# A change to a kernel

A Trainium2 kernel in raw Bass. Each change is traced through the code before it is run; then its result is given, and at the end why.

## The inputs

The reference program's inputs, by name, type and shape:

~~~text
x: float32 [4, 1024, 256]
ctx_1024: float32 [4, 77, 256]
mask_BxS2_bk0: bool [4, 77]
L0_attn_W_logA: float32 [16, 1, 16]
L0_attn_b_logA: float32 [16, 1]
L0_attn_W_XBC: float32 [16, 144, 16]
L0_attn_b_XBC: float32 [16, 144]
L0_attn_W_gate: float32 [16, 16, 16]
L0_attn_b_gate: float32 [16, 16]
L0_attn_W_out: float32 [256, 256]
L0_attn_b_out: float32 [256]
L0_xattn_q_w: float32 [256, 256]
L0_xattn_q_b: float32 [256]
L0_xattn_kv_w: float32 [256, 512]
L0_xattn_kv_b: float32 [512]
L0_xattn_proj_w: float32 [256, 256]
L0_xattn_proj_b: float32 [256]
L0_ffn_W1: float32 [256, 1024]
L0_ffn_b1: float32 [1024]
L0_ffn_W2: float32 [1024, 256]
L0_ffn_b2: float32 [256]
~~~

## The kernel

This version passes the check below. Parts that the changes do not touch are left out, as marked.

~~~python
from contextlib import ExitStack
import numpy as np
import concourse.bass as bass
from concourse import mybir
F = mybir.dt.float32
R = mybir.dt.float32r
U8 = mybir.dt.uint8
ALU = mybir.AluOpType
ACT = mybir.ActivationFunctionType
AX = mybir.AxisListType.X
B, T, D, H, CH, NS, S = 4, 1024, 256, 16, 16, 64, 77
NT = B * T // 128
GT = 2
NG = NT // GT
TPB = T // 128
WT = 162
NEG = -1.0e30
EPS = 1e-5
SCALE = 0.25
HS = H * S
NBLK = 10
GW = 128 * GT
DMA = 16
# ... lines 24 to 27 left out
def pv_blocks():
    for a in range(2):
        for k in range(3):
            for q in range(4):
                p = 2 * q + a
                m, end = 2 * S * p // 128 + k, (2 * S * (p + 1) - 1) // 128
# ... lines 34 to 36 left out
def v_blocks():
    for j, (p, m, _, _) in enumerate(PV):
        for h in (2 * p, 2 * p + 1):
            r0, r1 = max(S * h, 128 * m), min(S * h + S, 128 * m + blk_rows(m))
# ... lines 41 to 45 left out
def is_group(g):
    return 0 <= g < NG
def first(n):
    return n % TPB == 0
def final(n):
    return n % TPB == TPB - 1
def not_first(n):
    return n - n // TPB if n >= 0 else 0
def not_final(n):
    return n + 1 - (n + 1) // TPB if n >= 0 else 0
def cols(n):
    return slice(128 * (n % GT), 128 * (n % GT) + 128)
def halves(ap):
    return ap.rearrange("p (a b) -> p a b", a=2)
class Waits:
    def __init__(self, eng):
        self.eng, self.passed = eng, {}
    def wait_ge(self, sem, val):
        if val > self.passed.get(sem.name, 0):
            self.passed[sem.name] = val
            self.eng.wait_ge(sem, val)
class Banks:
    def __init__(self, banks):
        self.banks, self.n, self.over = banks, 0, [None] * len(banks)
    def take(self, pe, sem, val):
# ... lines 71 to 74 left out
        self.over[k] = (sem, val)
        return self.banks[k]
def build(nc, a, out):
    ctx = ExitStack()
    with ctx:
        def sb(name, shape, dt=F):
            return ctx.enter_context(nc.sbuf_tensor(name, shape, dt))
        def sem(name):
            return ctx.enter_context(nc.semaphore("s_" + name))
        psum = [ctx.enter_context(nc.psum_tensor(f"bank{i}", [128, 512], F)) for i in range(8)]
# ... lines 85 to 88 left out
        tokb = sb("tokb", [128, 2 * WT], R)
        onesr = sb("onesr", [128, 128], R)
        negb = sb("negb", [128, 1])
        negl = sb("negl", [128, 1])
        wg = sb("wg", [128, 2, 128])
        gbc = sb("gbc", [128, 2])
        ident = sb("ident", [128, 128])
        tri = sb("tri", [128, 128])
        ind = sb("ind", [128, 2, 128], R)
        wout = sb("wout", [128, 2, 256])
        qw = sb("qw", [128, 2, 256])
# ... lines 100 to 106 stand in the diff
        par = sb("par", [128, 2])
        bo = sb("bo", [128, 256])
        bp = sb("bp", [128, 256])
# ... lines 110 to 116 stand in the diff
        mcol = sb("mcol", [S, B], U8)
        xT = sb("xT", [128, 3, 2, GW])
        Bc = sb("Bc", [128, 2, 8, GW])
# ... lines 120 to 126 stand in the diff
        ec = sb("ec", [128, 2, 256])
        Xd = sb("Xd", [128, 2, 256])
        St = sb("St", [128, 2, 2, 4, 32])
        ST = sb("ST", [128, 2, 128])
# ... lines 131 to 150 stand in the diff
        indraw = E[:, 0, 1, 0:2, :]
        ctxT = P[:, 0, 0:2 * B * S].rearrange("p (a s) -> p a s", a=2)
        bv = P[0:S, 1, 0:256]
        one_s = P[0:S, 1, 256:256 + S]
        mrow = sb("mrow", [128, B * S], U8)
        vt = x2[0:S, :, :].rearrange("p a b -> p (a b)")[:, 0:B * 256].rearrange("p (b h c) -> p b h c", b=B, h=H)
        ld_x, ld_tok, ld_bc, ld_cst, ld_gate, ld_rb = (
            [sem(f"ld_xT{i}") for i in range(3)], sem("ld_tok"), sem("ld_bc"), sem("ld_cst"), sem("ld_gate"), sem("ld_rb"))
        ld_w, ld_w1, ld_b, ld_kv, ld_xr = sem("ld_w"), sem("ld_w1"), sem("ld_b"), sem("ld_kv"), (sem("ld_xr0"), sem("ld_xr1"))
# ... lines 160 to 167 stand in the diff
        bc_mm, bc_silu, gate_mm = sem("bc_mm"), sem("bc_silu"), sem("gate_mm")
        cum_mm, cum_hi, cum_lo, ec_mm, ec_exp = sem("cum_mm"), sem("cum_hi"), sem("cum_lo"), sem("ec_mm"), sem("ec")
        diff_mm, g_mm, decay_exp, causal, ag, y_mm = (
            sem("diff_mm"), sem("g_mm"), sem("decay_exp"), sem("causal"), sem("ag"), sem("y_mm"))
        inter_mm, y_dec, y_sum, y_gate = sem("inter_mm"), sem("y_dec"), sem("y_sum"), sem("y_gate")
        xd, state_mm, state, sT_mm, state_T = sem("xd"), sem("state_mm"), sem("state"), sem("sT_mm"), sem("state_T")
        x_bias, wout_mm, x1T_pe, x1T, x1b = sem("x_bias"), sem("wout_mm"), sem("x1T_pe"), sem("x1T"), sem("x1b")
        q_mm, q_T = sem("q_mm"), sem("q_T")
        s_mm, s_max, s_sub, p_exp, p_sum, p_rcp, p_norm = (
            sem("s_mm"), sem("s_max"), sem("s_sub"), sem("p_exp"), sem("p_sum"), sem("p_rcp"), sem("p_norm"))
# ... lines 178 to 184 stand in the diff
        b_tok, b_bc, b_gate, b_cum, b_ec, b_diff, b_g, b_y, b_inter = {}, {}, {}, {}, {}, {}, {}, {}, {}
        b_state, b_sT, b_wout, b_x1T, b_q, b_s, b_pT, b_pv = {}, {}, {}, {}, {}, {}, {}, {}
        b_proj, b_x2T, b_ffn1, b_ffn2, b_kv = {}, {}, {}, {}, {}
        block = ctx.enter_context(nc.Block())
        @block.tensor
        def _(eng):
            pe = Waits(eng)
            def tok(n):
                if not is_tile(n):
                    return
                g = n // GT
# ... lines 196 to 199 left out
                for q in range(4):
                    r = slice(32 * q, 32 * q + 2)
                    eng.matmul(b_tok[n, q][:, 0:2 * WT], onesr[r, :], tokb[r, :], start=True, stop=False)
                pe.wait_ge(ld_tok, 3 * DMA)
                pe.wait_ge(ld_x[g % 3], DMA * (g // 3 + 1))
                for h in range(2):
                    for q in range(4):
                        r = slice(32 * q, 32 * q + 32)
                        i = eng.matmul(b_tok[n, q][:, WT * h:WT * h + WT], xT[r, g % 3, h, cols(n)], wtok[r, h, :],
# ... lines 209 to 211 left out
            def bc(g, kind):
                if not is_group(g):
# ... lines 214 to 219 left out
                for h in range(2):
                    for q in range(4):
                        r = slice(32 * q, 32 * q + 32)
                        i = eng.matmul(b_bc[k, q][:, GW * h:GW * h + GW], wbc[r, h, kind, :], xT[r, g % 3, h, :],
# ... lines 224 to 226 left out
            def gate(n):
                if not is_tile(n):
                    return
                g = n // GT
                bk = b_gate[n] = banks.take(pe, y_gate, n + 1)
                pe.wait_ge(ld_gate, 3 * DMA)
                for h in range(2):
                    i = eng.matmul(bk[:, 128 * h:128 * h + 128], wg[:, h, :], xT[:, g % 3, h, cols(n)],
                                   start=True, stop=True)
                i.then_inc(gate_mm, 1)
            def cum(n):
                if not is_tile(n):
                    return
# ... lines 240 to 246 stand in the diff
                bk = b_ec[n] = banks.take(pe, ec_exp, not_first(n))
                pe.wait_ge(ind_r, 1)
                pe.wait_ge(cum_lo, n + 1)
                for h in range(2):
                    i = eng.matmul(bk[:, 128 * h:128 * h + 128], ind[:, h, :], DL[:, n % 2, :], start=True, stop=True)
                i.then_inc(ec_mm, 1)
            def diff(n, u):
                if not is_tile(n):
                    return
                for r in range(2):
# ... lines 257 to 263 left out
            def gmat(n, u):
                if not is_tile(n):
                    return
                g = n // GT
# ... lines 268 to 270 left out
                for q in range(4):
                    for r in range(2):
                        k = slice(64 * r, 64 * r + 64)
                        i = eng.matmul(b_g[n, u, r][:, 128 * q:128 * q + 128], Bc[k, g % 2, 2 * q + u, cols(n)],
                                       Cc[k, g % 2, 2 * q + u, cols(n)], start=True, stop=True)
# ... lines 276 to 290 left out
            def inter(n):
                if not is_tile(n) or first(n):
                    return
                g = n // GT
# ... lines 295 to 297 left out
                for h in range(2):
                    for q in range(4):
                        i = eng.matmul(bk[32 * q:32 * q + 32, 128 * h:128 * h + 128], St[:, (n - 1) % 2, h, q, :],
                                       Cc[:, g % 2, 2 * q + h, cols(n)], start=True, stop=True, skip_group_check=True)
# ... lines 302 to 313 left out
                i.then_inc(state_mm, 1)
            def state_turn(n):
                if not is_tile(n) or final(n):
                    return
                bk = b_sT[n] = banks.take(pe, state_T, 2 * not_final(n))
                pe.wait_ge(state, not_final(n))
                for h in range(2):
                    i = eng.transpose(bk[:, 128 * h:128 * h + 128], ST[:, h, :], ident[:, :])
                i.then_inc(sT_mm, 1)
            def out_proj(n):
# ... lines 324 to 330 stand in the diff
                                   start=k == 0, stop=k == 1)
                i.then_inc(wout_mm, 1)
            def x1_turn(n):
                if not is_tile(n):
                    return
                bk = b_x1T[n] = banks.take(pe, x1T, n + 1)
                pe.wait_ge(ln_out[0], n + 1)
                for k in range(2):
                    i = eng.transpose(bk[:, 128 * k:128 * k + 128], x1[:, n % 4, 128 * k:128 * k + 128], ident[:, :])
                i.then_inc(x1T_pe, 1)
            def query(n):
                if not is_tile(n):
                    return
                bk = b_q[n] = banks.take(pe, q_T, 2 * n + 2)
                pe.wait_ge(x1T, n + 1)
# ... lines 346 to 352 stand in the diff
                    return
                for q in range(4):
# ... lines 355 to 368 stand in the diff
            def p_turn(n):
                if not is_tile(n):
                    return
                pe.wait_ge(p_norm, 4 * (n + 1))
                for j in range(3):
                    m0, m1 = 4 * j, min(4 * j + 4, NBLK)
                    bk = b_pT[n, j] = banks.take(pe, *((pT_dve, n + 1) if j == 1 else (pT_act, 2 * n + 1 + j // 2)))
                    for m in range(m0, m1):
                        w = blk_rows(m)
                        i = eng.transpose(bk[0:w, 128 * (m - m0):128 * (m - m0) + 128], P[:, n % 2, 128 * m:128 * m + w],
                                          ident[:, :])
                    i.then_inc(pT_mm, 1)
            def pv(n):
                if not is_tile(n):
                    return
                bk = b_pv[n] = banks.take(pe, o_T, n + 1)
                pe.wait_ge(v_stack, V_STACKS * DMA)
                pe.wait_ge(pT_act, 2 * n + 2)
                pe.wait_ge(pT_dve, n + 1)
                for j, (p, m, begin, end) in enumerate(PV):
                    w, q, h = blk_rows(m), p // 2, p % 2
                    i = eng.matmul(bk[32 * q:32 * q + 32, 128 * h:128 * h + 128], vb[0:w, n // TPB, j, :], PT[0:w, m, :],
                                   start=begin and h == 0, stop=end, skip_group_check=True)
                i.then_inc(pv_mm, 1)
            def attn_proj(n):
                if not is_tile(n):
                    return
# ... lines 396 to 402 stand in the diff
                    return
                bk = b_x2T[n] = banks.take(pe, u_lo, n + 1)
                pe.wait_ge(ln_out[1], n + 1)
                for k in range(2):
                    i = eng.transpose(bk[:, 128 * k:128 * k + 128], x2[:, n % 5, 128 * k:128 * k + 128], ident[:, :])
                i.then_inc(x2T_pe, 1)
# ... lines 409 to 415 stand in the diff
                    for k, (wm, um) in enumerate(((w1h, uh), (w1h, uh), (w1l, uh), (w1l, uh), (w1h, ul), (w1h, ul))):
                        i = eng.matmul(bk[:, 0:GW], wm[:, k % 2, 128 * m:128 * m + 128], um[:, k % 2, :],
                                       start=k == 0, stop=k == 5)
                    i.then_inc(ffn1_mm, 1)
            def ffn2(n):
# ... lines 421 to 429 stand in the diff
                pe.wait_ge(kv_one, 1)
                pe.wait_ge(kv_valid, 1)
                eng.matmul(bk[0:S, 0:B], one_s, valid[:, :], start=True, stop=True).then_inc(n_valid, 1)
                pe.wait_ge(ld_kv, 7 * DMA)
                for m in range(2):
                    bk = b_kv["k", m] = banks.take(pe, k_diag, 2 * m + 2)
                    for k in range(2):
                        i = eng.matmul(bk[:, 0:B * S], kvw[:, k, 128 * m:128 * m + 128], ctxT[:, k, :],
                                       start=k == 0, stop=k == 1)
                    i.then_inc(k_mm, 1)
                for b in range(B):
                    bk = b_kv["v", b] = banks.take(pe, v_bias, b + 1)
                    for k in range(2):
                        i = eng.matmul(bk[0:S, 0:256], ctxT[:, k, b * S:(b + 1) * S], kvw[:, k, 256:512],
                                       start=k == 0, stop=k == 1)
                    i.then_inc(v_mm, 1)
            for t in SLOTS:
                odd = t % 2
# ... lines 448 to 454 left out
                if odd:
# ... lines 456 to 460 left out
                bc((t + 2) // 2, odd)
# ... lines 462 to 465 left out
                if not odd:
# ... lines 467 to 476 left out
                if odd:
# ... lines 478 to 482 left out
        def _(eng):
# ... lines 484 to 499 left out
            def bc(g, kind):
                if not is_group(g):
                    return
                k, dst = 2 * g + kind, (Cc if kind else Bc)
                act.wait_ge(ld_bc, 2 * DMA)
                act.wait_ge(g_mm, 4 * GT * (g - 1))
                act.wait_ge(inter_mm, not_first(GT * (g - 1) - 1))
                for q in range(4):
                    act.wait_ge(bc_mm, 4 * k + q + 1)
                    for h in range(2):
                        p = 2 * q + h
                        eng.activation(dst[:, g % 2, p, :], b_bc[k, q][:, GW * h:GW * h + GW], ACT.Silu,
                                       bias=bbc[:, kind, p:p + 1]).then_inc(bc_silu, 1)
            def cum_top(n):
# ... lines 514 to 517 left out
                act.wait_ge(cum_mm, n + 1)
                eng.copy(DL[:, n % 2, :], b_cum[n][:, 0:128]).then_inc(cum_hi, 1)
# ... lines 520 to 536 left out
                                   ACT.Exp).then_inc(decay_exp, 1)
            def state_turn(n):
                if not is_tile(n) or final(n):
                    return
                act.wait_ge(s_zero, 1)
                act.wait_ge(inter_mm, not_first(n - 1))
                act.wait_ge(sT_mm, not_final(n))
                for r in range(2):
                    k, c = slice(64 * r, 64 * r + 64), slice(16 * r, 16 * r + 16)
                    eng.copy(St[k, n % 2, :, :, c],
                             b_sT[n][k, 0:256].rearrange("p (a q c) -> p a q c", a=2, c=32)[:, :, :, c]).then_inc(state_T, 1)
# ... lines 548 to 564 stand in the diff
                    return
                act.wait_ge(s_sub, 4 * n + 4)
                eng.activation(P[:, n % 2, :], P[:, n % 2, :], ACT.Exp, scale=SCALE).then_inc(p_exp, 1)
            def p_turn(n):
                if not is_tile(n):
                    return
                w = blk_rows(9)
                act.wait_ge(v_mm, B)
                act.wait_ge(pv_mm, n)
                act.wait_ge(pT_mm, 3 * n + 1)
                eng.copy(PT[:, 0:4, :], b_pT[n, 0][:, :].rearrange("p (a b) -> p a b", b=128)).then_inc(pT_act, 1)
                act.wait_ge(pT_mm, 3 * n + 3)
                eng.copy(PT[:, 8, :], b_pT[n, 2][:, 0:128])
                eng.copy(PT[0:w, 9, :], b_pT[n, 2][0:w, 128:256]).then_inc(pT_act, 1)
# ... lines 579 to 587 stand in the diff
                act.wait_ge(ffn1_mm, 8 * (n // GT))
                act.wait_ge(x2T_pe, n + 1)
                eng.copy(uh[:, :, cols(n)], halves(b_x2T[n][:, 0:256])).then_inc(u_hi, 1)
# ... lines 591 to 601 stand in the diff
                tok(t + 2)
                x1_turn(t - 2)
                if odd:
                    u_top(t - 5)
                    u_top(t - 4)
                else:
                    hidden((t - 6) // 2, range(0, 3))
                bc((t + 2) // 2, odd)
                query(t - 2)
                cum_top(t + 2)
                p_turn(t - 3)
                if not odd:
# ... lines 614 to 619 left out
                if not odd:
                    hidden((t - 6) // 2, range(6, 8))
        @block.vector
        def _(eng):
            dve = Waits(eng)
            def start():
                eng.memset(onesr[:, :].bitcast(F), 1.0).then_inc(ones, 1)
                dve.wait_ge(ld_tok, 3 * DMA)
                eng.tensor_copy(tokb[:, :], tokraw).then_inc(tokb_hi, 1)
                dve.wait_ge(tokb_hi, 1)
                eng.scalar_tensor_tensor(out=tokb[:, :], in0=tokb[:, :].bitcast(F), scalar=negb[:, 0:1], in1=tokraw,
                                         op0=ALU.mult, op1=ALU.add).then_inc(tokb_lo, 1)
                eng.memset(Xt[:, :, :, :], 0.0).then_inc(x_zero, 1)
            def start_rows():
                dve.wait_ge(ld_rb, 2 * DMA)
# ... lines 635 to 654 stand in the diff
                dve.wait_ge(n_valid, 1)
                eng.reciprocal(nval[:, :], bk[0:S, 0:B]).then_inc(v_norm, 1)
                dve.wait_ge(v_norm, 1)
                eng.tensor_tensor(nval[:, :], bk[0:S, 0:B], nval[:, :], ALU.mult).then_inc(v_norm, 1)
                dve.wait_ge(v_norm, 2)
                eng.tensor_tensor(valid[:, :], valid[:, :], nval[:, :], ALU.mult).then_inc(v_norm, 1)
                for m in range(2):
                    dve.wait_ge(k_mm, m + 1)
                    for r in range(2):
                        eng.tensor_scalar(kbd[:, :, m, r, :], b_kv["k", m][:, 0:B * S].rearrange("p (b s) -> p b s", s=S),
                                          kbc[:, m:m + 1], par[:, r:r + 1], ALU.add, ALU.mult).then_inc(k_diag, 1)
                for b in range(B):
                    dve.wait_ge(v_mm, b + 1)
                    eng.tensor_tensor(vt[:, b, :, :], b_kv["v", b][0:S, 0:256].rearrange("p (h c) -> p h c", c=16),
                                      bv[:, :].rearrange("p (h c) -> p h c", c=16), ALU.add).then_inc(v_bias, 1)
                dve.wait_ge(v_norm, 3)
                for b in range(B):
                    dve.wait_ge(v_bias, b + 1)
                    eng.tensor_scalar(vt[:, b, :, :], vt[:, b, :, :], valid[:, b:b + 1], None,
                                      ALU.mult).then_inc(v_ready, 1)
            def log_a(n):
# ... lines 676 to 685 stand in the diff
                if not is_tile(n):
                    return
                dve.wait_ge(ld_gate, 3 * DMA)
                dve.wait_ge(cum_hi, n + 1)
                eng.scalar_tensor_tensor(out=DL[:, n % 2, :], in0=DL[:, n % 2, :].bitcast(F), scalar=negl[:, 0:1],
                                         in1=b_cum[n][:, 0:128], op0=ALU.mult, op1=ALU.add).then_inc(cum_lo, 1)
            def a_times_g(n, u):
                if not is_tile(n):
                    return
                h = 2 * n + u
# ... lines 696 to 749 left out
            def norm_out(k, n, r):
                s_ = st[:, k, n % 2, :]
                dve.wait_ge(ln_rstd[k], n + 1)
                eng.tensor_scalar(r, r, s_[:, 6:7], s_[:, 9:10], ALU.subtract, ALU.mult).then_inc(ln_out[k], 1)
# ... lines 754 to 763 left out
            def ln2_stats(n):
# ... lines 765 to 768 left out
                dve.wait_ge(proj_mm, n + 1)
# ... lines 770 to 773 left out
            def ln3_stats(n):
# ... lines 775 to 778 left out
                dve.wait_ge(ffn2_mm, n + 1)
# ... lines 780 to 783 left out
            def soft_sub(n, qs):
# ... lines 785 to 787 left out
                for q in qs:
                    v = b_s[n, q][:, 0:4 * S].rearrange("p (h s) -> p h s", s=S)
                    m_ = mx[:, n % 2, 4 * q:4 * q + 4]
                    dve.wait_ge(s_mm, 4 * n + q + 1)
                    eng.tensor_reduce(m_, v, AX, ALU.max).then_inc(s_max, 1)
                    dve.wait_ge(s_max, 4 * n + q + 1)
                    eng.tensor_tensor(P[:, n % 2, 4 * S * q:4 * S * q + 4 * S].rearrange("p (h s) -> p h s", s=S), v,
                                      m_.unsqueeze(2).to_broadcast([128, 4, S]), ALU.subtract).then_inc(s_sub, 1)
            def soft_sum(n):
# ... lines 797 to 800 left out
                eng.tensor_reduce(rc[:, n % 2, :], P[:, n % 2, :].rearrange("p (h s) -> p h s", s=S), AX,
# ... lines 802 to 804 left out
            def p_turn(n):
                if not is_tile(n):
                    return
                dve.wait_ge(v_mm, B)
                dve.wait_ge(pv_mm, n)
                dve.wait_ge(pT_mm, 3 * n + 2)
                eng.tensor_copy(PT[:, 4:8, :], b_pT[n, 1][:, :].rearrange("p (a b) -> p a b", b=128)).then_inc(pT_dve, 1)
            def u_rest(n):
                if not is_tile(n):
                    return
                dve.wait_ge(ffn1_mm, 8 * (n // GT))
# ... lines 816 to 821 stand in the diff
                log_a(t + 2)
                a_times_g(t, 0)
                y_decay(t)
                y_out(t - 1)
                if odd:
                    u_rest(t - 5)
                    u_rest(t - 4)
                    ln3_stats(t - 7)
                if t == -2:
                    start_rows()
                cum_rest(t + 2)
                ln1_stats(t - 1)
                if odd:
# ... lines 835 to 840 stand in the diff
                soft_sub(t - 2, range(0, 2))
                a_times_g(t, 1)
                soft_sub(t - 2, range(2, 4))
                state_add(t)
                soft_sum(t - 2)
                if odd:
                    ln3_stats(t - 6)
                ln2_stats(t - 3)
# ... lines 849 to 856 stand in the diff
            def x_resid(n):
                if not is_tile(n):
                    return
                pool.wait_ge(ld_b, 5 * DMA)
                pool.wait_ge(ld_xr[n % 2], DMA * (n // 2 + 1))
                eng.tensor_tensor(xr[:, n % 2, :], xr[:, n % 2, :], bo[:, :], ALU.add).then_inc(x_bias, 1)
            def decay(n, u):
                if not is_tile(n):
                    return
                h = 2 * n + u
                pool.wait_ge(decay_exp, 2 * h + 2)
                if not final(n):
                    pool.wait_ge(tok_silu, 4 * n + 4)
                    pool.wait_ge(state_mm, not_final(n - 2))
                    eng.tensor_tensor(
                        Xd[:, n % 2, :].rearrange("p (q a r c) -> p q a r c", q=4, a=2, r=2)[:, :, u, :, :],
                        Xt[:, n % 4, :, :].rearrange("p (q a) (k c) -> p q a k c", a=2, c=16)[:, :, u, 0:3:2, :],
                        E[:, h % 4, :, :, 127].rearrange("p r q -> p q r").unsqueeze(3).to_broadcast([128, 4, 2, 16]),
# ... lines 875 to 898 left out
            def x2_bias(n):
                if not is_tile(n):
                    return
                pool.wait_ge(x2T_pe, n + 1)
                eng.tensor_tensor(x2[:, n % 5, :], x2[:, n % 5, :], b2[:, :], ALU.add).then_inc(x2b, 1)
            def soft_norm(n, js):
                if not is_tile(n):
                    return
                pool.wait_ge(p_rcp, n + 1)
                for j in js:
# ... lines 909 to 919 stand in the diff
                    x2_bias(t - 5)
                    x2_bias(t - 4)
                    ln3_rstd(t - 7)
# ... lines 923 to 928 stand in the diff
        @block.sync
        def _(eng):
            sp = Waits(eng)
            def load_x(g):
                if not is_group(g) or g < 2:
                    return
                sp.wait_ge(tok_mm, 4 * GT * (g - 2))
                sp.wait_ge(gate_mm, GT * (g - 2))
                sp.wait_ge(bc_mm, 8 * (g - 2))
                eng.dma_start(xT[:, g % 3, :, :], a["xT"][:, :, GW * g:GW * g + GW]).then_inc(ld_x[g % 3], DMA)
            def start():
                eng.dma_start(wtok[:, :, :], a["wtok"]).then_inc(ld_tok, DMA)
# ... lines 941 to 947 stand in the diff
                eng.dma_start(ident[:, :], a["ident"]).then_inc(ld_cst, DMA)
                eng.dma_start(mhalf[:, :], a["mhalf"]).then_inc(ld_cst, DMA)
                eng.dma_start(wg[:, :, :], a["wg"]).then_inc(ld_gate, DMA)
                eng.dma_start(gbc[:, :], a["gb"]).then_inc(ld_gate, DMA)
                eng.dma_start(negl[:, :], a["negl"]).then_inc(ld_gate, DMA)
                eng.dma_start(rbraw, a["rb"]).then_inc(ld_rb, DMA)
                eng.dma_start(indraw, a["ind"]).then_inc(ld_rb, DMA)
                eng.dma_start(xT[:, 1, :, :], a["xT"][:, :, GW:2 * GW]).then_inc(ld_x[1], DMA)
# ... lines 956 to 964 stand in the diff
                                  (mcol[:, :], "mcol"), (mrow[:, :], "mrow")):
                    eng.dma_start(dst, a[name]).then_inc(ld_kv, DMA)
            def stack_v():
                sp.wait_ge(v_zero, 1)
                sp.wait_ge(v_ready, B)
                for j, m, h, r0, r1 in v_blocks():
                    eng.dma_start(vb[r0 - 128 * m:r1 - 128 * m, :, j, 16 * (h % 2):16 * (h % 2) + 16],
                                  vt[r0 - S * h:r1 - S * h, :, h, :]).then_inc(v_stack, DMA)
            def load_resid(n):
                if not is_tile(n):
                    return
                sp.wait_ge(ln_add[0], n - 1)
                eng.dma_start(xr[:, n % 2, :], a["x"][128 * n:128 * n + 128, :]).then_inc(ld_xr[n % 2], DMA)
            def rows(n):
                if not is_tile(n):
                    return
                sp.wait_ge(rb_init, 2)
                sp.wait_ge(diff_mm, 4 * (n - 1))
                sp.wait_ge(cum_lo, n + 1)
                for k in range(4):
                    eng.dma_start(RB[32 * k + 8:32 * k + 10, n % 2, :].rearrange("p (h t) -> p h t", h=4).bitcast(F),
                                  DL[32 * k:32 * k + 8, n % 2, :].bitcast(F)).then_inc(cum_rows[n % 2], DMA)
            def store_out(n):
                if not is_tile(n):
                    return
                sp.wait_ge(ln_out[2], n + 1)
                eng.dma_start(out[128 * n:128 * n + 128, :], res[:, n % 2, :]).then_inc(store[n % 2], DMA)
            start()
            for t in SLOTS:
                odd = t % 2
# ... lines 995 to 1000 stand in the diff
                if not odd:
# ... lines 1002 to 1007 stand in the diff
           L0_attn_W_gate, L0_attn_b_gate, L0_attn_W_out, L0_attn_b_out, L0_xattn_q_w, L0_xattn_q_b,
           L0_xattn_kv_w, L0_xattn_kv_b, L0_xattn_proj_w, L0_xattn_proj_b, L0_ffn_W1, L0_ffn_b1,
           L0_ffn_W2, L0_ffn_b2):
    import concourse.bacc as _bacc
    from concourse.bass_utils import run_bass_kernel_spmd as _run
    f = np.float32
    A = np.asarray
    def kmajor(w):
        return w.reshape(-1, 128, w.shape[1]).transpose(1, 0, 2)
    def col(v):
        return v.reshape(-1, 128).T
    def rows(v, n):
        return np.broadcast_to(A(v), (n, A(v).shape[0]))
    xf = A(x).reshape(B * T, D)
    kvw, kvb = A(L0_xattn_kv_w), A(L0_xattn_kv_b)
    mask = A(mask_BxS2_bk0)
    wx, bx, wl, bl = A(L0_attn_W_XBC), A(L0_attn_b_XBC), A(L0_attn_W_logA), A(L0_attn_b_logA)
    gw = A(L0_attn_W_gate)
    order = np.array([16 * (2 * (2 * q + h) + r) + c for h in range(2) for q in range(4) for r in range(2)
                      for c in range(16)])
    wtok = np.zeros((128, 2, WT), f)
    tokb = np.zeros((128, 2 * WT), f)
    wbc = np.zeros((128, 2, 2, 128), f)
    bbc = np.zeros((128, 2, 8), f)
# ... lines 1032 to 1045 stand in the diff
        for h in range(2):
            for r in range(2):
                n = 2 * (2 * q + h) + r
                i = slice(32 * q + 16 * r, 32 * q + 16 * r + 16)
                par[i, r] = 1.0
                wtok[i, h, 64 * r:64 * r + 64] = wx[n, 16:80].T
                wtok[i, h, 128 + 16 * r:144 + 16 * r] = wx[n, 0:16].T
                wtok[i, h, 160 + r] = wl[n, 0]
                for k in range(2):
                    tokb[32 * q + k, WT * h + 64 * r:WT * h + 64 * r + 64] = bx[n, 16:80]
                    tokb[32 * q + k, WT * h + 128 + 16 * r:WT * h + 144 + 16 * r] = bx[n, 0:16]
# ... lines 1057 to 1061 left out
    idx = np.arange(128)
    arrays = {
        "x": xf,
        "xT": xf.T[order].reshape(2, 128, B * T).transpose(1, 0, 2),
        "wtok": wtok, "tokb": tokb, "negb": negb, "wbc": wbc, "bbc": bbc, "wg": wg, "negl": negl,
        "la": la, "rb": rb.reshape(128, 512), "ind": ind, "par": par,
        "ident": np.eye(128, dtype=f), "tri": (idx[:, None] <= idx[None, :]).astype(f),
        "mhalf": np.full((128, 1), -0.5, f),
        "wout": kmajor(A(L0_attn_W_out).T[order]), "pw": kmajor(A(L0_xattn_proj_w)[order]),
        "qw": kmajor(A(L0_xattn_q_w)[:, order]),
        "kvw": kmajor(np.concatenate([kvw[:, 0:256][:, order], kvw[:, 256:512]], 1)),
        "w1": kmajor(A(L0_ffn_W1)), "w2": kmajor(A(L0_ffn_W2)),
# ... lines 1074 to 1076 left out
        "bv": rows(kvb[256:512], S),
        "ctxT": A(ctx_1024).reshape(B * S, D).T.reshape(2, 128, B * S).transpose(1, 0, 2),
        "mcol": mask.T, "mrow": np.broadcast_to(mask.reshape(1, B * S), (128, B * S)),
# ... lines 1080 to 1082 left out
    for name, v in arrays.items():
        v = np.ascontiguousarray(v)
        maps[f"in_{name}"] = v
        aps[name] = nc.dram_tensor(f"in_{name}", v.shape, mybir.dt.from_np(v.dtype), kind="ExternalInput").ap()
    out = nc.dram_tensor("out_0", (B * T, D), F, kind="ExternalOutput").ap()
    build(nc, aps, out)
    r = _run(nc, [maps], core_ids=[0])
    return r.results[0]["out_0"].reshape(B, T, D)
~~~

## The check

Each version is built for the chip and then run in the instruction-level simulator with its race detector on. The run must end, and the outputs must be finite and agree with the reference within bounds. A version can fail by a data race, a semaphore race, a deadlock, NaN or inf, wrong values, a read of memory that it has not written, or a refusal by the build. The simulator fills memory that was never written with NaN and refuses most reads of bytes that still belong to an earlier tile.

## Change 1, to the kernel above

~~~diff
--- before.py
+++ after.py
@@ -100,7 +100,8 @@
         pw = sb("pw", [128, 2, 256])
         w1h = sb("w1h", [128, 2, 1024], R)
         w1l = sb("w1l", [128, 2, 1024], R)
-        w2 = sb("w2", [128, 8, 256])
+        w2h = sb("w2h", [128, 8, 256], R)
+        w2l = sb("w2l", [128, 8, 256], R)
         b1c = sb("b1c", [128, 8])
         qbc = sb("qbc", [128, 2])
         kbc = sb("kbc", [128, 2])
@@ -110,7 +111,7 @@
         b2 = sb("b2", [128, 256])
         mhalf = sb("mhalf", [128, 1])
         kbd = sb("kbd", [128, B, 2, 2, S])
-        mr = sb("mr", [128, B, 4 * S], R)
+        mr = sb("mr", [128, B, 2 * S], R)
         vb = sb("vb", [128, B, len(PV), 32])
         valid = sb("valid", [S, B])
         nval = sb("nval", [S, B])
@@ -120,7 +121,7 @@
         Cc = sb("Cc", [128, 2, 8, GW])
         Bt = sb("Bt", [128, 3, 1024])
         Xt = sb("Xt", [128, 4, 8, 48])
-        la = sb("la", [128, 2, 128])
+        la = sb("la", [128, 128])
         DL = sb("DL", [128, 2, 128], R)
         RB = sb("RB", [128, 2, 512], R)
         E = sb("E", [128, 4, 2, 4, 128])
@@ -131,20 +132,22 @@
         yT = sb("yT", [128, 2, 256])
         xr = sb("xr", [128, 2, 256])
         x1 = sb("x1", [128, 4, 256])
-        tT = sb("tT", [128, 2, 256])
-        qT = sb("qT", [128, 2, 2, 128])
+        tT = sb("tT", [128, 256])
+        qT = sb("qT", [128, 2, 128])
         P = sb("P", [128, 2, HS])
         PT = sb("PT", [128, NBLK, 128])
-        oT = sb("oT", [128, 2, 256])
+        oT = sb("oT", [128, 256])
         x2 = sb("x2", [128, 5, 256])
         uh = sb("uh", [128, 2, GW], R)
         ul = sb("ul", [128, 2, GW], R)
-        hT = sb("hT", [128, 8, GW])
+        hr = sb("hr", [128, 2, 2, GW])
+        hh = sb("hh", [128, 8, GW], R)
+        hl = sb("hl", [128, 8, GW], R)
         res = sb("res", [128, 2, 256])
         mx = sb("mx", [128, 2, 16])
         rc = sb("rc", [128, 2, 16])
         st = sb("st", [128, 3, 2, 10])
-        w1raw = hT[:, :, :].rearrange("p a b -> p (a b)").rearrange("p (a b) -> p a b", a=2)
+        wraw = hr[:, :, :, :].rearrange("p a b c -> p (a b c)")
         kvw = PT[:, 0:8, :].rearrange("p a b -> p (a b)").rearrange("p (a b) -> p a b", a=2)
         tokraw = PT[:, 0:8, :].rearrange("p a b -> p (a b)")[:, 0:2 * WT]
         rbraw = E[:, 0, 0, :, :].rearrange("p a b -> p (a b)")
@@ -160,8 +163,8 @@
         v_stack, cum_rows, store = sem("v_stack"), (sem("cum_rows0"), sem("cum_rows1")), (sem("store0"), sem("store1"))
         ld_la, ones, rb_init, ind_r = sem("ld_la"), sem("ones"), sem("rb_init"), sem("ind_r")
         x_zero, s_zero, v_zero, tokb_hi, tokb_lo = sem("x_zero"), sem("s_zero"), sem("v_zero"), sem("tokb_hi"), sem("tokb_lo")
-        w1_hi, w1_lo, kv_one, kv_valid, mask_row, v_norm = (
-            sem("w1_hi"), sem("w1_lo"), sem("kv_one"), sem("kv_valid"), sem("mask_row"), sem("v_norm"))
+        w_hi, w_lo, kv_one, kv_valid, mask_row, v_norm = (
+            sem("w_hi"), sem("w_lo"), sem("kv_one"), sem("kv_valid"), sem("mask_row"), sem("v_norm"))
         n_valid, k_mm, k_diag, v_mm, v_bias, v_ready = (
             sem("n_valid"), sem("k_mm"), sem("k_diag"), sem("v_mm"), sem("v_bias"), sem("v_ready"))
         tok_mm, tokb_silu, tok_silu, la_cp = sem("tok_mm"), sem("tokb_silu"), sem("tok_silu"), sem("la_cp")
@@ -178,7 +181,7 @@
         pT_mm, pT_act, pT_dve, pv_mm, o_T, proj_mm = (
             sem("pT_mm"), sem("pT_act"), sem("pT_dve"), sem("pv_mm"), sem("oT"), sem("proj_mm"))
         x2T_pe, u_hi, u_lo, x2b = sem("x2T_pe"), sem("u_hi"), sem("u_lo"), sem("x2b")
-        ffn1_mm, relu, ffn2_mm = sem("ffn1_mm"), sem("relu"), sem("ffn2_mm")
+        ffn1_mm, relu, h_top, h_rest, ffn2_mm = sem("ffn1_mm"), sem("relu"), sem("h_top"), sem("h_rest"), sem("ffn2_mm")
         ln_add, ln_stats, ln_aggr, ln_eps, ln_rstd, ln_out = (
             [sem(f"{name}{k}") for k in (1, 2, 3)]
             for name in ("ln_add", "ln_stats", "ln_aggr", "ln_eps", "ln_rstd", "ln_out"))
@@ -240,7 +243,7 @@
                 bk = b_cum[n] = banks.take(pe, cum_lo, n + 1)
                 pe.wait_ge(ld_cst, 3 * DMA)
                 pe.wait_ge(la_cp, 4 * n + 4)
-                eng.matmul(bk[:, 0:128], la[:, n % 2, :], tri[:, :], start=True, stop=True).then_inc(cum_mm, 1)
+                eng.matmul(bk[:, 0:128], la[:, :], tri[:, :], start=True, stop=True).then_inc(cum_mm, 1)
             def ecum(n):
                 if not is_tile(n) or first(n):
                     return
@@ -324,7 +327,7 @@
                 if not is_tile(n):
                     return
                 bk = b_wout[n] = banks.take(pe, ln_add[0], n + 1)
-                pe.wait_ge(ld_w, 4 * DMA)
+                pe.wait_ge(ld_w, 3 * DMA)
                 pe.wait_ge(y_gate, n + 1)
                 for k in range(2):
                     i = eng.matmul(bk[:, 0:256], yT[:, n % 2, 128 * k:128 * k + 128], wout[:, k, :],
@@ -346,7 +349,7 @@
                 for m in range(2):
                     for k in range(2):
                         i = eng.matmul(bk[:, 128 * m:128 * m + 128], qw[:, k, 128 * m:128 * m + 128],
-                                       tT[:, n % 2, 128 * k:128 * k + 128], start=k == 0, stop=k == 1)
+                                       tT[:, 128 * k:128 * k + 128], start=k == 0, stop=k == 1)
                 i.then_inc(q_mm, 1)
             def score(n):
                 if not is_tile(n):
@@ -355,14 +358,14 @@
                     b_s[n, q] = banks.take(pe, s_sub, 4 * n + q + 1)
                 pe.wait_ge(mask_row, B)
                 for q in range(4):
-                    eng.matmul(b_s[n, q][:, 0:4 * S], onesr[32 * q:32 * q + 1, :], mr[32 * q:32 * q + 1, n // TPB, :],
+                    eng.matmul(b_s[n, q][:, 0:4 * S], onesr[32 * q:32 * q + 1, :], mr[32 * q:32 * q + 1, n // TPB, :].unsqueeze(1).to_broadcast([1, 2, 2 * S]),
                                start=True, stop=False)
                 pe.wait_ge(k_diag, 4)
                 pe.wait_ge(q_T, 2 * n + 2)
                 for h in range(2):
                     for q in range(4):
                         r = slice(32 * q, 32 * q + 32)
-                        i = eng.matmul(b_s[n, q][:, 2 * S * h:2 * S * h + 2 * S], qT[r, n % 2, h, :],
+                        i = eng.matmul(b_s[n, q][:, 2 * S * h:2 * S * h + 2 * S], qT[r, h, :],
                                        kbd[r, n // TPB, h, :, :].rearrange("p r s -> p (r s)"), start=False, stop=h == 1)
                         if h == 1:
                             i.then_inc(s_mm, 1)
@@ -396,7 +399,7 @@
                 bk = b_proj[n] = banks.take(pe, ln_add[1], n + 1)
                 pe.wait_ge(o_T, n + 1)
                 for k in range(2):
-                    i = eng.matmul(bk[:, 0:256], oT[:, n % 2, 128 * k:128 * k + 128], pw[:, k, :], start=k == 0, stop=k == 1)
+                    i = eng.matmul(bk[:, 0:256], oT[:, 128 * k:128 * k + 128], pw[:, k, :], start=k == 0, stop=k == 1)
                 i.then_inc(proj_mm, 1)
             def x2_turn(n):
                 if not is_tile(n):
@@ -409,7 +412,7 @@
             def ffn1(g, ms):
                 if not is_group(g):
                     return
-                pe.wait_ge(w1_lo, 2)
+                pe.wait_ge(w_lo, 2)
                 pe.wait_ge(u_lo, GT * (g + 1))
                 for m in ms:
                     bk = b_ffn1[g, m] = banks.take(pe, relu, 8 * g + m + 1)
@@ -421,9 +424,12 @@
                 if not is_tile(n):
                     return
                 bk = b_ffn2[n] = banks.take(pe, ln_add[2], n + 1)
+                pe.wait_ge(w_lo, 4)
                 for m in range(8):
-                    pe.wait_ge(relu, 8 * (n // GT) + m + 1)
-                    i = eng.matmul(bk[:, 0:256], hT[:, m, cols(n)], w2[:, m, :], start=m == 0, stop=m == 7)
+                    pe.wait_ge(h_rest, 4 * (n // GT) + m // 2 + 1)
+                    for k, (hm, wm) in enumerate(((hh, w2h), (hh, w2l), (hl, w2h))):
+                        i = eng.matmul(bk[:, 0:256], hm[:, m, cols(n)], wm[:, m, :], start=m == 0 and k == 0,
+                                       stop=m == 7 and k == 2)
                 i.then_inc(ffn2_mm, 1)
             def keys_values():
                 bk = b_kv["n"] = banks.take(pe, v_norm, 2)
@@ -548,17 +554,17 @@
             def x1_turn(n):
                 if not is_tile(n):
                     return
-                act.wait_ge(q_mm, n - 1)
+                act.wait_ge(q_mm, n)
                 act.wait_ge(x1T_pe, n + 1)
-                eng.copy(tT[:, n % 2, :], b_x1T[n][:, 0:256]).then_inc(x1T, 1)
+                eng.copy(tT[:, :], b_x1T[n][:, 0:256]).then_inc(x1T, 1)
             def query(n):
                 if not is_tile(n):
                     return
                 act.wait_ge(ld_b, 5 * DMA)
-                act.wait_ge(s_mm, 4 * (n - 1))
+                act.wait_ge(s_mm, 4 * n)
                 act.wait_ge(q_mm, n + 1)
                 for m in range(2):
-                    eng.activation(qT[:, n % 2, m, :], b_q[n][:, 128 * m:128 * m + 128], ACT.Identity,
+                    eng.activation(qT[:, m, :], b_q[n][:, 128 * m:128 * m + 128], ACT.Identity,
                                    bias=qbc[:, m:m + 1]).then_inc(q_T, 1)
             def p_soft(n):
                 if not is_tile(n):
@@ -579,9 +585,9 @@
             def o_turn(n):
                 if not is_tile(n):
                     return
-                act.wait_ge(proj_mm, n - 1)
+                act.wait_ge(proj_mm, n)
                 act.wait_ge(pv_mm, n + 1)
-                eng.copy(oT[:, n % 2, :], b_pv[n][:, 0:256]).then_inc(o_T, 1)
+                eng.copy(oT[:, :], b_pv[n][:, 0:256]).then_inc(o_T, 1)
             def u_top(n):
                 if not is_tile(n):
                     return
@@ -591,11 +597,11 @@
             def hidden(g, ms):
                 if not is_group(g):
                     return
-                act.wait_ge(w1_lo, 2)
-                act.wait_ge(ffn2_mm, GT * g)
+                act.wait_ge(w_lo, 4)
                 for m in ms:
+                    act.wait_ge(h_rest, 4 * g + m // 2 - 1)
                     act.wait_ge(ffn1_mm, 8 * g + m + 1)
-                    eng.activation(hT[:, m, :], b_ffn1[g, m][:, 0:GW], ACT.Relu, bias=b1c[:, m:m + 1]).then_inc(relu, 1)
+                    eng.activation(hr[:, m // 2 % 2, m % 2, :], b_ffn1[g, m][:, 0:GW], ACT.Relu, bias=b1c[:, m:m + 1]).then_inc(relu, 1)
             for t in SLOTS:
                 odd = t % 2
                 exp_diff(t, 1)
@@ -635,20 +641,13 @@
                 for i in range(2):
                     eng.tensor_copy(RB[:, i, :], rbraw).then_inc(rb_init, 1)
                 eng.tensor_copy(ind[:, :, :], indraw).then_inc(ind_r, 1)
-            def start_w1():
-                dve.wait_ge(ld_w1, DMA)
-                for k in range(2):
-                    eng.tensor_copy(w1h[:, k, :], w1raw[:, k, :]).then_inc(w1_hi, 1)
-                    dve.wait_ge(w1_hi, k + 1)
-                    eng.tensor_tensor(w1l[:, k, :], w1raw[:, k, :], w1h[:, k, :].bitcast(F),
-                                      ALU.subtract).then_inc(w1_lo, 1)
             def start_mask():
                 eng.memset(one_s, 1.0).then_inc(kv_one, 1)
                 dve.wait_ge(ld_kv, 7 * DMA)
                 eng.tensor_scalar(valid[:, :], mcol[:, :], -1.0, 1.0, ALU.mult, ALU.add).then_inc(kv_valid, 1)
                 for b in range(B):
                     eng.tensor_scalar(mr[:, b, :].rearrange("p (h s) -> p h s", s=S),
-                                      mrow[:, b * S:(b + 1) * S].unsqueeze(1).to_broadcast([128, 4, S]), NEG, None,
+                                      mrow[:, b * S:(b + 1) * S].unsqueeze(1).to_broadcast([128, 2, S]), NEG, None,
                                       ALU.mult).then_inc(mask_row, 1)
             def keys_values():
                 bk = b_kv["n"]
@@ -676,10 +675,10 @@
                 if not is_tile(n):
                     return
                 dve.wait_ge(ld_la, DMA)
-                dve.wait_ge(cum_mm, n - 1)
+                dve.wait_ge(cum_mm, n)
                 for q in range(4):
                     v = b_tok[n, q][:, 0:2 * WT].rearrange("p (a c) -> p a c", c=WT)
-                    to = la[:, n % 2, :].rearrange("p (a r k) -> p a r k", a=2, r=2)[:, :, :, q:q + 5:4]
+                    to = la[:, :].rearrange("p (a r k) -> p a r k", a=2, r=2)[:, :, :, q:q + 5:4]
                     dve.wait_ge(tok_silu, 4 * n + q + 1)
                     eng.tensor_copy(to, v[:, :, 160:162].unsqueeze(3).to_broadcast([128, 2, 2, 2])).then_inc(la_cp, 1)
             def cum_rest(n):
@@ -816,6 +815,13 @@
                 dve.wait_ge(u_hi, n + 1)
                 eng.tensor_tensor(ul[:, :, cols(n)], halves(b_x2T[n][:, 0:256]), uh[:, :, cols(n)].bitcast(F),
                                   ALU.subtract).then_inc(u_lo, 1)
+            def h_low(g, j):
+                if not is_group(g):
+                    return
+                dve.wait_ge(ffn2_mm, GT * g)
+                dve.wait_ge(h_top, 4 * g + j + 1)
+                eng.tensor_tensor(hl[:, 2 * j:2 * j + 2, :], hr[:, j % 2, :, :], hh[:, 2 * j:2 * j + 2, :].bitcast(F),
+                                  ALU.subtract).then_inc(h_rest, 1)
             start()
             for t in SLOTS:
                 odd = t % 2
@@ -835,6 +841,8 @@
                     ln3_out(t - 7)
                 p_turn(t - 3)
                 ln1_out(t - 1)
+                if not odd:
+                    h_low((t - 6) // 2, 0)
                 if t == 0:
                     start_mask()
                     keys_values()
@@ -849,8 +857,10 @@
                 if odd:
                     ln3_out(t - 6)
                 ln2_out(t - 3)
-                if t == 2:
-                    start_w1()
+                if not odd:
+                    h_low((t - 6) // 2, 1)
+                    h_low((t - 6) // 2, 2)
+                    h_low((t - 6) // 2, 3)
         @block.gpsimd
         def _(eng):
             pool = Waits(eng)
@@ -909,11 +919,27 @@
                     v = P[:, n % 2, 4 * S * j:4 * S * j + 4 * S].rearrange("p (h s) -> p h s", s=S)
                     eng.tensor_tensor(v, v, rc[:, n % 2, 4 * j:4 * j + 4].unsqueeze(2).to_broadcast([128, 4, S]),
                                       ALU.mult).then_inc(p_norm, 1)
+            def split_w(c):
+                pool.wait_ge(ld_w1, DMA * (c + 1))
+                dst = (w1h[:, c, :], w1l[:, c, :]) if c < 2 else (
+                    w2h[:, 4 * c - 8:4 * c - 4, :].rearrange("p a b -> p (a b)"),
+                    w2l[:, 4 * c - 8:4 * c - 4, :].rearrange("p a b -> p (a b)"))
+                eng.tensor_copy(dst[0], wraw).then_inc(w_hi, 1)
+                pool.wait_ge(w_hi, c + 1)
+                eng.tensor_tensor(dst[1], wraw, dst[0].bitcast(F), ALU.subtract).then_inc(w_lo, 1)
+            def h_hi(g, j):
+                if not is_group(g):
+                    return
+                pool.wait_ge(ffn2_mm, GT * g)
+                pool.wait_ge(relu, 8 * g + 2 * j + 2)
+                eng.tensor_copy(hh[:, 2 * j:2 * j + 2, :], hr[:, j % 2, :, :]).then_inc(h_top, 1)
             eng.memset(St[:, :, :, :, :], 0.0).then_inc(s_zero, 1)
             eng.memset(vb[:, :, :, :], 0.0).then_inc(v_zero, 1)
             for t in SLOTS:
                 odd = t % 2
                 decay(t, 1)
+                if not odd:
+                    h_hi((t - 6) // 2, 0)
                 soft_norm(t - 3, range(0, 4))
                 x1_bias(t - 2)
                 if odd:
@@ -923,6 +949,16 @@
                 ln1_rstd(t - 1)
                 x_resid(t)
                 decay(t + 1, 0)
+                if not odd:
+                    h_hi((t - 6) // 2, 1)
+                    h_hi((t - 6) // 2, 2)
+                    h_hi((t - 6) // 2, 3)
+                if t == 1:
+                    split_w(0)
+                    split_w(1)
+                if t == 2:
+                    split_w(2)
+                    split_w(3)
                 if odd:
                     ln3_rstd(t - 6)
                 ln2_rstd(t - 3)
@@ -941,7 +977,7 @@
                 eng.dma_start(tokraw, a["tokb"]).then_inc(ld_tok, DMA)
                 eng.dma_start(negb[:, :], a["negb"]).then_inc(ld_tok, DMA)
                 eng.dma_start(xT[:, 0, :, :], a["xT"][:, :, 0:GW]).then_inc(ld_x[0], DMA)
-                eng.dma_start(la[:, :, :], a["la"]).then_inc(ld_la, DMA)
+                eng.dma_start(la[:, :], a["la"]).then_inc(ld_la, DMA)
                 eng.dma_start(wbc[:, :, :, :], a["wbc"]).then_inc(ld_bc, DMA)
                 eng.dma_start(bbc[:, :, :], a["bbc"]).then_inc(ld_bc, DMA)
                 eng.dma_start(tri[:, :], a["tri"]).then_inc(ld_cst, DMA)
@@ -956,9 +992,12 @@
             def start_weights():
                 for dst, name in ((bo, "bo"), (bp, "bp"), (b2, "b2"), (qbc, "qb"), (b1c, "b1")):
                     eng.dma_start(dst[:, :], a[name]).then_inc(ld_b, DMA)
-                for dst, name in ((wout, "wout"), (qw, "qw"), (pw, "pw"), (w2, "w2")):
+                for dst, name in ((wout, "wout"), (qw, "qw"), (pw, "pw")):
                     eng.dma_start(dst[:, :, :], a[name]).then_inc(ld_w, DMA)
-                eng.dma_start(w1raw, a["w1"]).then_inc(ld_w1, DMA)
+            def load_w(c):
+                sp.wait_ge(w_lo, c)
+                src = a["w1"][:, c, :] if c < 2 else a["w2"][:, 4 * c - 8:4 * c - 4, :].rearrange("p a b -> p (a b)")
+                eng.dma_start(wraw, src).then_inc(ld_w1, DMA)
             def start_kv():
                 sp.wait_ge(tokb_lo, 1)
                 for dst, name in ((kvw, "kvw"), (ctxT, "ctxT"), (kbc[:, :], "kb"), (par[:, :], "par"), (bv, "bv"),
@@ -995,6 +1034,7 @@
                 if t == -1:
                     start_kv()
                     start_weights()
+                    load_w(0)
                 store_out(t - 7)
                 rows(t + 2)
                 load_resid(t + 1)
@@ -1002,6 +1042,12 @@
                     load_x(t // 2 + 2)
                 if t == 0:
                     stack_v()
+                if t == 1:
+                    load_w(1)
+                if t == 2:
+                    load_w(2)
+                if t == 3:
+                    load_w(3)
             for i in range(2):
                 sp.wait_ge(store[i], DMA * NT // 2)
 def kernel(x, ctx_1024, mask_BxS2_bk0, L0_attn_W_logA, L0_attn_b_logA, L0_attn_W_XBC, L0_attn_b_XBC,
@@ -1032,14 +1078,14 @@
     wg = np.zeros((128, 2, 128), f)
     rb = np.zeros((128, 4, 128), f)
     ind = np.zeros((128, 2, 128), f)
-    la = np.zeros((128, 2, 128), f)
+    la = np.zeros((128, 128), f)
     par = np.zeros((128, 2), f)
     negl = np.zeros((128, 1), f)
     negb = np.zeros((128, 1), f)
     for q in range(4):
         negb[32 * q + 1] = -1.0
         negl[32 * q + 4:32 * q + 8] = -1.0
-        la[0, :, 32 * q + 8:32 * q + 10] = 1.0
+        la[0, 32 * q + 8:32 * q + 10] = 1.0
         for k in range(4):
             rb[32 * q + k, k] = -1.0
             rb[32 * q + 4 + k, k] = -1.0
~~~

### Trace

1. Hunks in order.
   - `w2` becomes `w2h`/`w2l` (R); `mr` is halved; `la`, `tT`, `qT`, `oT` go to one buffer each.
   - `hT` becomes `hr` (two pair slots), `hh` and `hl`; `wraw` aliases `hr`.
   - Semaphores: `w_hi`, `w_lo`, `h_top`, `h_rest`.
   - PE: `cum`, `out_proj` (`ld_w` 3), `query`, `score` with a broadcast `mr`, `attn_proj`, `ffn1` (`w_lo` 2), `ffn2` with three products per `m`.
   - ACT: `x1_turn`, `query`, `o_turn` wait one tile tighter; `hidden` writes `hr` and waits on `h_rest`.
   - DVE: `start_w1` removed, mask for two heads, `log_a` wait, new `h_low`.
   - Pool: new `split_w`, `h_hi`. SP: new `load_w`. Host: `la` loses an axis.

2. Space. Growth per partition is +8192 (w2) −2464 (mr) −512 (la) −3072 (tT, qT, oT) +12288 (hr, hh, hl) = +14432 bytes. Lines 85 to 88 are left out, but the host arrays give `wtok` 1296, `wbc` 2048 and `bbc` 64. `PV` has 17 entries (heads pair p=4 spans blocks 4, 5, 6, the other seven span two), so `vb` is 8704. Adding every printed buffer gives about 211796 bytes, and about 212060 if small ones round up to 32. The Trainium skill's SBUF page leaves about 208 KiB, 212992 bytes. The sum fits by under 1 KiB, with the unseen lines as the remaining doubt.

3. `la` in one buffer: can `log_a(n)` overwrite what `cum(n-1)` still reads? It waits `cum_mm, n`, so `cum(n-1)` is complete. Can that stall? DVE already passed `cum_rest(n-1)` in the slot before, which waits `cum_hi, n`, itself after `cum_mm, n`. The constants at columns 32q+8 and 32q+9 lie outside k = q, q+4, and the host array is (128, 128). Closed.

4. `tT`, `qT`, `oT`. `x1_turn(n)` waits `q_mm, n`, already required by ACT's own `query(n-1)`. `query(n)` waits `s_mm, 4 * n`, so `score(n-1)` has read `qT`. `o_turn(n)` waits `proj_mm, n`. Each covers the one reader.

5. `mr` broadcast: [1, 154] taken twice is 308 values, the 4S columns of the output. All heads have the same mask row, so the values agree. The operand is a zero-step middle dim on a moving read; the Trainium skill does not say it is barred.

6. `split_w` and `load_w`. `load_w(c)` waits `w_lo, c`, so chunk c−1 has been split before `wraw` is overwritten; `split_w(c)` waits `ld_w1, DMA * (c + 1)`. Only one load is in flight at a time. Readers: `ffn1` waits `w_lo` 2, `ffn2` waits 4, and `hidden` waits 4 before it overwrites `hr`. No byte conflict. The order is less easy: Pool's slot 2 holds `split_w(3)`, while SP issues `load_w(3)` in slot 3, after `rows(5)` and `load_resid(4)`. The latter waits `ln_add[0]` 3, which comes after `out_proj(2)`. PE's slot order is left out, so whether PE meets `p_turn(0)`, which needs Pool's slot 3, before `out_proj(2)` cannot be read. That is a possible stall, not shown.

7. The `hr` ring. Pairs j = 0..3 use slot j % 2. `hidden` at m waits `h_rest, 4 * g + m // 2 - 1`. For g = 0: m = 0 and 1 ask for −1, m = 2 and 3 ask for 0, m = 4 and 5 ask for 1, m = 6 and 7 ask for 2. So pair 3 (m = 6, 7) is written only after `h_low(0, 1)` has finished. That protects the bytes: `h_low` itself waits `h_top`, so Pool's read of the pair is done as well. `hh` and `hl` reuse is covered by `ffn2_mm, GT * g`.

8. Does the order on the queues let `h_low(0, 1)` come in time? Take the first real trip, t = 6, where (t−6)//2 = 0.
   - Pool, after `decay(t + 1, 0)`: `h_hi(0, 1)`, `h_hi(0, 2)`, `h_hi(0, 3)`, and only then `ln2_rstd(t - 3)`, that is `ln2_rstd(3)`.
   - DVE near the slot's end: `ln2_stats(3)`, then `ln2_out(3)`, and only then `h_low(0, 1)`, `h_low(0, 2)`, `h_low(0, 3)`.
   - ACT at the slot's end: `hidden(0, range(6, 8))`.

9. `h_hi(0, 1)` waits `relu` 4: m = 2, 3, with no pending condition. `h_hi(0, 2)` waits `relu` 6: m = 4, 5, which need `h_rest` 1. That is `h_low(0, 0)`, placed before `soft_sub(t - 2, range(0, 2))` on DVE and fed by `h_hi(0, 0)` at the start of Pool's slot. Those can go through.

10. `h_hi(0, 3)` executes `pool.wait_ge(relu, 8 * g + 2 * j + 2)` = 8, so the activations for m = 6 and 7 must be done. ACT's m = 6 first waits `h_rest` 2, incremented by `h_low(0, 1)`. On DVE that instruction stands behind `ln2_out(3)`. The printed `norm_out` begins `dve.wait_ge(ln_rstd[k], n + 1)`; for layer norm 2 and n = 3 this is `ln_rstd[1]` ≥ 4. The bodies of `ln2_out` and `ln2_rstd` are left out, but `norm_out(k, n, r)` is the printed consumer of `ln_rstd`, and the Pool routine named for that value is `ln2_rstd(3)`, queued behind `h_hi(0, 3)`.

11. Could something break the chain? `Waits` drops a wait only when that engine has passed the value: ACT has passed 1 on `h_rest` at most, Pool 6 on `relu`. Tile 3 is valid, so no early return applies. Earlier counts cannot satisfy `ln_rstd[1]` ≥ 4, since tiles 0 to 2 give 3. Waits on each engine block its later instructions in program order. The loop is therefore Pool `h_hi(0, 3)` → ACT m = 6 → DVE `h_low(0, 1)` → DVE `ln2_out(3)` → Pool `ln2_rstd(3)` → Pool `h_hi(0, 3)`, at every schedule.

12. Weighing. Buffer ownership closes everywhere printed, and the space sum is tight but under the limit. The waits in step 10 form a cycle in slot 6 that no timing avoids; step 6 offers a possible earlier stall of the same kind. The forecast is a run that stops with Pool, ACT and DVE waiting on each other.

Verdict before the run: it deadlocks (chance of passing: 4 in 100).

### Result

The version deadlocked.

~~~text
DeadlockException: Deadlock detected!
simulate(): machine quiescent with 56 timeline(s) still parked — deadlock:
  core 0 I-10109: parked on SemWait { wait: SyncWait { sync_type: semaphore, id: 209, ant_name: Some("s_ln_rstd2"), wait_mode: sem_ge_imm, wait_value: Some(4), wait_reg: None }, receive_overhead_ns: 7 }
  core 0 I-1211: parked on SemWait { wait: SyncWait { sync_type: semaphore, id: 192, ant_name: Some("s_relu"), wait_mode: sem_ge_imm, wait_value: Some(7), wait_reg: None }, receive_overhead_ns: 29 }
[cut]
~~~

## Trying a fix

Step 10 found it. DVE parks in `ln2_out(3)` on `s_ln_rstd2` at 4; `s_relu` at 7 is likely PE's bank wait. Pool's wait for 8 is not printed before the cut. Moving only `h_hi(…, 3)` behind `ln2_rstd(t - 3)` must supply the fourth `ln_rstd[1]` count.

~~~diff
--- before.py
+++ after.py
@@ -953,5 +953,4 @@
                     h_hi((t - 6) // 2, 1)
                     h_hi((t - 6) // 2, 2)
-                    h_hi((t - 6) // 2, 3)
                 if t == 1:
                     split_w(0)
@@ -963,4 +962,6 @@
                     ln3_rstd(t - 6)
                 ln2_rstd(t - 3)
+                if not odd:
+                    h_hi((t - 6) // 2, 3)
         @block.sync
         def _(eng):
~~~

`h_hi(0, 1)` and `h_hi(0, 2)` need `relu` 4 and 6, for which `h_rest` 1 suffices. Pool then reaches `ln2_rstd(3)`, DVE leaves `ln2_out(3)`, `h_low(0, 1)` brings `h_rest` to 2, and ACT can bring `relu` to 8. Counts and space stay the same. The risk is a later stall in PE's left-out order, or a race or wrong value that the deadlock hid; the printed waits show none, so a pass is likelier. Chance of passing: 79 in 100.

The patched version passed the check.

The run confirms that the new Pool order ends the deadlock and that no race or wrong value was hidden behind it; it was not run on a chip. The two hunks together are one move, which cures the fault and adds no wait. It gives up starting the last pair's split before `ln2_rstd(t - 3)`. That Pool raises `ln_rstd[1]` there was a guess at left-out lines, which the pass bears out. The printed code shows no second place to mend.

## Why change 1 failed

The rule comes from the code: each engine passes its waits in program order, so a producer queued behind a wait that depends on its own consumer never runs.

Before the change `hT` held all eight slices of a group, and `hidden` waited on `ffn1_mm` and `ffn2_mm`, never on a split by Pool and DVE in the same slot.

A chip would hang too: the Trainium skill's page on debugging hangs names unsatisfiable semaphore waits as a cause.

The trace in hindsight. The forecast was right, and steps 10 and 11 decided it. Step 2's growth of 14432 bytes recounts. Step 10 rested partly on the left-out bodies of `ln2_out` and `ln2_rstd`: the printed semaphore bears out the wait, and the patched version, in which only the place of `h_hi(…, 3)` against `ln2_rstd` changed, bears out the producer. Its pass also settles step 6's possible earlier stall, step 2's space doubt and step 5's broadcast, all of which it keeps.

To carry over. When a short ring buffer is split between engines, write out one slot's queue order on each engine and check that the instruction freeing a ring entry does not stand behind a wait whose producer is queued after the consumer of the refilled entry.
